# A change to a kernel

A Trainium2 kernel in raw Bass for eight cores. Each change is traced through the code before it is run; then its result is given, and at the end why.

## The inputs

The reference program's inputs, by name, type and shape, before any split over the cores:

~~~text
L0_attn_a_x: float32 [16, 1024, 256]
L0_attn_a_Wq: float32 [256, 128]
L0_attn_a_bq: float32 [128]
L0_attn_a_Wk: float32 [256, 128]
L0_attn_a_bk: float32 [128]
L0_attn_a_Wv: float32 [256, 128]
L0_attn_a_bv: float32 [128]
L0_attn_a_Wg: float32 [256, 128]
L0_attn_a_bg: float32 [128]
L0_attn_a_Wo: float32 [128, 256]
L0_attn_a_bo: float32 [256]
L0_attn_a_gamma: float32 [256]
L0_attn_a_beta: float32 [256]
L0_attn_b_conv_w: float32 [256, 1, 4]
L0_attn_b_conv_b: float32 [256]
L0_attn_b_Win: float32 [256, 80]
L0_attn_b_b_in: float32 [80]
L0_attn_b_Wout: float32 [16, 256]
L0_attn_b_b_out: float32 [256]
L0_attn_b_A_log: float32 [16]
L0_ffn_w_gate: float32 [704, 256]
L0_ffn_w_up: float32 [704, 256]
L0_ffn_w_down: float32 [256, 704]
~~~

## The kernel

This version passes the check below. Parts that the changes do not touch are left out, as marked.

~~~python
from contextlib import ExitStack
import concourse.bass as bass
from concourse import mybir
F32 = mybir.dt.float32
F16 = mybir.dt.float16
BF16 = mybir.dt.bfloat16
I32 = mybir.dt.int32
ALU = mybir.AluOpType
ACT = mybir.ActivationFunctionType
AX_X = mybir.AxisListType.X
P = 128
CORES = 8
QUADRANT = 32
LN_EPS = 1e-5
QBLOCK = 16
# ... lines 16 to 29 left out
class WeightQuantizer:
    GATE, UP, DOWN = range(3)
    def __init__(self, nc, ctx, ident, ident16, w_gate, w_up, w_down, gateT, upT, downT, downT_low, units, floors,
                 peak_bank, turn_banks):
        def sb(name, shape, dtype=F32):
            return ctx.enter_context(nc.sbuf_tensor(f"w_{name}", shape, dtype))
        def sem(name):
            return ctx.enter_context(nc.semaphore(f"w_{name}"))
        self.nc, self.ident, self.ident16 = nc, ident, ident16
        self.w_gate, self.w_up, self.w_down = w_gate, w_up, w_down
        self.gateT, self.upT, self.downT, self.downT_low = gateT, upT, downT, downT_low
        self.units, self.floors = units, floors
# ... lines 42 to 73 left out
    def load_gate(self, sp):
        half, full = P // 2, self.full
# ... lines 76 to 78 left out
        sp.dma_start(gate[0:half, full], self.w_gate[body:self.inter]).then_inc(self.loaded[0], 16)
        sp.dma_start(gate[half:P, full], self.w_up[0:half]).then_inc(self.loaded[0], 16)
# ... lines 81 to 86 left out
    def scales_on_vector(self, dve, j):
        nc = self.nc
        scale, inverse, done = self.blocks(self.scale, j), self.blocks(self.inverse, j), self.SCALE_STEPS * j
        if j == 0:
            nc.vector.tensor_copy(self.ident16[:], self.ident[:]).then_inc(self.peaked, 1)
# ... lines 92 to 100 left out
    def peaks_on_vector(self, dve):
        nc, half = self.nc, P // 2
# ... lines 103 to 112 left out
    def peaks_on_tensor(self, pe):
        pe.wait_ge(self.peaked, self.PEAKED)
        self.nc.tensor.transpose(self.peaks_ps, self.peaks[:], self.ident[:]).then_inc(self.peaks_turned, 1)
# ... lines 116 to 127 left out
    def lifts_on_vector(self, dve):
        nc, unit, inv_unit, units, products, ready = self.nc, self.unit, self.inv_unit, self.units, self.products, self.lift_ready
# ... lines 130 to 132 left out
        nc.vector.memset(self.floors[:, IB:IB + XB], X_LIFT * SCALE_FLOOR).then_inc(ready, 1)
        nc.vector.memset(units[:, 3:4], -0.5).then_inc(ready, 1)
        nc.vector.memset(units[:, 4:5], LN_EPS * X_LIFT ** -2).then_inc(ready, 1)
# ... lines 136 to 138 left out
        nc.vector.tensor_scalar(units[:, 0:1], unit[:, 0:1], 1.0 / (X_LIFT * W_LIFT), None, ALU.mult).then_inc(ready, 1)
        dve.wait_ge(ready, 7)
        nc.vector.tensor_scalar(units[:, 1:2], inv_unit[:, 0:1], -H_LIFT / (X_LIFT * W_LIFT), None, ALU.mult).then_inc(ready, 1)
# ... lines 142 to 190 left out
    def turn_rounds(self):
# ... lines 192 to 194 left out
        for first, count in chunks_of(len(row_tiles), 4):
            for c in range(self.hidden // P):
                turns = [(self.rows(j)[:, m * self.hidden + c * P:m * self.hidden + (c + 1) * P], slice(i * P, (i + 1) * P))
                         for i, (j, m) in enumerate(row_tiles[first:first + count])]
                leaves = []
                for weight, dest, lo, hi in ((self.GATE, self.gateT, 0, edge), (self.UP, self.upT, edge, 2 * edge)):
                    begin, end = max(lo, first * P), min(hi, (first + count) * P)
                    if begin < end:
                        parts = [dest[:, o, c, begin - lo:end - lo] for o in range(2)]
                        leaves.append((weight, slice(begin - first * P, end - first * P), *parts))
                rounds.append((turns, max(j for j, _ in row_tiles[first:first + count]) + 1, leaves))
        D = self.hidden
        for first, count in chunks_of(self.downT.shape[1], 2):
            turns = []
            for c in range(first, first + count):
                at = (c - first) * D
                for i in range(D // P):
                    cols = slice(at + i * P, at + (i + 1) * P)
                    turns.append((self.down[:, i, c * P:(c + 1) * P], cols))
            rounds.append((turns, 3, [(self.DOWN, slice(0, count * D), self.downT[:, first:first + count],
                                       self.downT_low[:, first:first + count])]))
        return rounds
    def highs_through(self, r):
        return sum(len(leaves) for _, _, leaves in self.rounds[:r + 1])
    def lows_through(self, r):
        return self.highs_through(r)
    def bank(self, r):
        return self.turn_banks[:, r % self.turn_banks.shape[1]]
    def shaped(self, ap, like):
        return ap if len(like.shape) == 2 else ap.rearrange("p (a b) -> p a b", b=like.shape[2])
    def turn_on_tensor(self, pe, r):
        turns, jobs, _ = self.rounds[r]
        pe.wait_ge(self.quantized, jobs)
        before = r - self.turn_banks.shape[1]
        if before >= 0:
            pe.wait_ge(self.high_ready, self.highs_through(before))
            pe.wait_ge(self.low_ready, self.lows_through(before))
        for source, cols in turns:
            last = self.nc.tensor.transpose(self.bank(r)[:, cols], source, self.ident[:])
        last.then_inc(self.turned, 1)
    def high_on_scalar(self, act, r):
        act.wait_ge(self.turned, r + 1)
        act.wait_ge(self.lift_ready, self.LIFTED)
        for weight, cols, high, _ in self.rounds[r][2]:
            self.nc.scalar.activation(high, self.shaped(self.bank(r)[:, cols], high), ACT.Identity,
                                      scale=self.lift[:, weight:weight + 1]).then_inc(self.high_ready, 1)
    def low_on_vector(self, dve, r):
        leaves = self.rounds[r][2]
        dve.wait_ge(self.high_ready, self.highs_through(r))
# ... lines 244 to 250 stand in the diff
    G = T * P
    groups = batches * seq // G
    per_batch = seq // G
    DC = D // P
    BASE = 32
    SMALL = 6
# ... lines 257 to 260 left out
    def sb(name, shape):
        return ctx.enter_context(nc.sbuf_tensor(name, shape, F32))
    def sem(name):
        return ctx.enter_context(nc.semaphore(name))
    w_qkg = sb("w_qkg", [P, 3, DC, S])
    w_v = sb("w_v", [P, DC, S])
    w_o = sb("w_o", [P, D])
    b_qkg = sb("b_qkg", [P, 3])
    bv_all = sb("bv_all", [P, S])
    bo_all = sb("bo_all", [P, D])
    gamma_all = sb("gamma_all", [P, D])
    beta_all = sb("beta_all", [P, D])
# ... lines 273 to 280 left out
    norm = sb("norm", [P, T, D])
    residual = sb("residual", [P, 2, T, D])
# ... lines 283 to 287 left out
    masked = sb("masked", [P, SMALL, T, BASE])
    diagonal = sb("diagonal", [P, T, BASE])
    scoresT = sb("scoresT", [P, T, P])
    keys = sb("keys", [P, T, S])
    state = sb("state", [P, 2 * T, S])
    outT = keys[:].rearrange("p t s -> p (t s)")
# ... lines 294 to 299 stand in the diff
    ident_in, masks_in, weights_in, biases_in, bo_in, beta_in, output_in, later_in = (
        sem("ident_in"), sem("masks_in"), sem("a_weights_in"), sem("a_biases_in"), sem("bo_in"), sem("beta_in"),
        sem("a_output_in"), sem("later_in"))
    x_loaded = [sem(f"x_loaded{i}") for i in range(2)]
    constants = sem("a_constants")
    bn_ready, x_stats, x_rstd_ready, norm_ready = sem("bn_ready"), sem("x_stats"), sem("x_rstd_ready"), sem("norm_ready")
# ... lines 306 to 311 left out
    masked_ready, diagonal_ready = sem("masked_ready"), sem("diagonal_ready")
    off_ready, scores_ready = sem("off_ready"), sem("scores_ready")
    keys_done, keys_ready, update_done, state_ready = sem("keys_done"), sem("keys_ready"), sem("update_done"), sem("state_ready")
    out_done, outT_ready, y_done, y_ready = sem("out_done"), sem("outT_ready"), sem("y_done"), sem("y_ready")
# ... lines 316 to 318 left out
    x_view = x_in.rearrange("b (h t p) d -> (b h) p t d", t=T, p=P)
# ... lines 320 to 325 left out
    quantizer = quantizer_of(ctx, update_ps, proj_ps)
    PLACES = 4
    ALL = (0, 1, 2)
    turn_places = [(groups, place) for place in range(PLACES)]
# ... lines 330 to 332 left out
    MIDDLE = 4
    def rounds_at(k, place):
        if (k, place) not in turn_places:
# ... lines 336 to 341 stand in the diff
        return x_res[:, bass.ds(n * T + t, 1), :].rearrange("p o d -> p (o d)")
    def sync(sp):
        def load(n, i):
            sp.dma_start(x_res[:, bass.ds(n * T, T), :], x_view[bass.ds(n, 1)].rearrange("o p t d -> p (o t) d")
                         ).then_inc(x_loaded[i], 16)
        load(0, 0)
        load_ident(sp, ident_in)
        for i, w in enumerate((Wq, Wk, Wg)):
            sp.dma_start(w_qkg[:, i], w.rearrange("(c p) s -> p c s", p=P)).then_inc(weights_in, 16)
        sp.dma_start(w_v[:], Wv.rearrange("(c p) s -> p c s", p=P)).then_inc(weights_in, 16)
        for i, b in enumerate((bq, bk, bg)):
            sp.dma_start(b_qkg[:, i:i + 1], b.rearrange("(p o) -> p o", o=1)).then_inc(biases_in, 16)
        sp.dma_start(bv_all[:], bv.partition_broadcast(P)).then_inc(biases_in, 16)
        sp.dma_start(bo_all[:], bo.partition_broadcast(P)).then_inc(bo_in, 16)
        load(1, 1)
        quantizer.load_gate(sp)
        load_masks(sp, masks_in)
        sp.dma_start(beta_all[:], beta.partition_broadcast(P)).then_inc(beta_in, 16)
        quantizer.load_others(sp)
        sp.dma_start(w_o[:], Wo).then_inc(output_in, 16)
        sp.dma_start(gamma_all[:], gamma.partition_broadcast(P)).then_inc(output_in, 16)
        for pair in range(1, groups // 2):
            for i in range(2):
                sp.wait_ge(x_loaded[i], pair * 16)
# ... lines 366 to 371 stand in the diff
        nc.gpsimd.memset(scoresT[:], 0.0).then_inc(constants, 1)
        pool.wait_ge(constants, 4)
        def add_bo(n, p):
# ... lines 375 to 377 left out
            if n >= 2:
                pool.wait_ge(y_ready, n - 1)
            nc.gpsimd.tensor_tensor(residual[:, p], norm[:], broadcast(bo_all[:].unsqueeze(1), [P, T, D]),
                                    ALU.add).then_inc(bo_ready, 1)
        def add_beta(n):
# ... lines 383 to 385 left out
            xn = x_res[:, bass.ds(n * T, T), :]
            nc.gpsimd.tensor_tensor(xn, xn, broadcast(beta_all[:].unsqueeze(1), [P, T, D]),
                                    ALU.add).then_inc(beta_ready, 1)
        def step(k, p, parts=ALL):
            if k == 0:
                add_bo(k, p)
            if live(k - 1, groups):
# ... lines 393 to 397 left out
            if 1 in parts and live(k - 2, groups):
# ... lines 399 to 408 left out
            if live(k + 1, groups):
# ... lines 410 to 420 left out
            if live(k - 1, groups):
                pool.wait_ge(decay_ready, STEPS * k)
            if k >= 1 and live(k, groups):
# ... lines 424 to 426 left out
            if 2 in parts and live(k - 2, groups):
# ... lines 428 to 430 left out
                nc.gpsimd.tensor_tensor(y[:], y[:], broadcast(gamma_all[:].unsqueeze(1), [P, T, D]),
                                        ALU.mult).then_inc(scaled_ready, 1)
            if k == groups:
                add_beta(groups - 1)
# ... lines 435 to 440 stand in the diff
                    pe.wait_ge(k_ready, n + 1)
                    if n >= 1:
                        pe.wait_ge(masked_ready, n)
            else:
                pe.wait_ge(decay_ready, STEPS * n + HALVES * (i - 1) + half + 1)
            if i == SMALL and half == 0 and n >= 1:
                pe.wait_ge(off_ready, n)
            qn, kn = qk[:, p, 0], qk[:, p, 1]
            for c in range(half * T // HALVES, (half + 1) * T // HALVES):
                if i < SMALL:
                    for b in range(P // BASE):
                        t0 = c * P + b * BASE
                        last = nc.tensor.matmul(
                            small_ps[b * BASE:(b + 1) * BASE, (i * T + c) * BASE:(i * T + c + 1) * BASE],
                            kn[:, t0:t0 + BASE], qn[:, t0:t0 + BASE], start=True, stop=True)
# ... lines 456 to 461 left out
                                                qn[:, c * P + t0:c * P + t0 + m], start=True, stop=True)
            last.then_inc(level_done, 1)
        def y_product(n):
# ... lines 465 to 470 stand in the diff
                last = nc.tensor.matmul(y_ps[:, t // 2, (t % 2) * D:(t % 2 + 1) * D],
                                        outT[:, t * P:(t + 1) * P], w_o[:], start=True, stop=True)
            last.then_inc(y_done, 1)
        def transposes(n, p, c):
            if c == 0:
# ... lines 476 to 478 left out
            for t in range(T):
                last = nc.tensor.transpose(proj_ps[:, c, t * P:(t + 1) * P],
                                           norm[:, t, c * P:(c + 1) * P], ident[:])
# ... lines 482 to 494 left out
        def turn(k, place):
            for i in rounds_at(k, place):
                if i == 0:
                    pe.wait_ge(k_ready, groups)
                    pe.wait_ge(g_ready, groups)
                    pe.wait_ge(v_ready, groups)
                quantizer.turn_on_tensor(pe, i)
        def step(k, p, parts=ALL):
# ... lines 503 to 508 stand in the diff
                level(n, r, 0, 1)
                level(n, r, 1, 0)
                level(n, r, 1, 1)
            if k == 2:
                quantizer.powers_on_tensor(pe)
            if 0 in parts and live(k - 2, groups):
                y_product(k - 2)
            for i in range(2, 8):
                if a and i in (3, 4):
                    transposes(k, p, i - 3)
                for half in range(HALVES):
                    if b:
                        level(n, r, i, half)
                    if a and i == 5:
                        project(2, 1, half, g_done)
                    if a and i == 6:
                        if half == 0:
                            pe.wait_ge(q_ready, k + 1)
                        v_product((2 * half, 2 * half + 1), k, half == 1)
# ... lines 528 to 534 left out
                            pe.wait_ge(normT_ready, DC * k + c + 1)
                            project(0, 2, c, q_done)
                        for c in range(DC):
                            project(1, 0, c, k_done)
# ... lines 539 to 544 stand in the diff
                for c in range(T):
# ... lines 546 to 557 stand in the diff
                    out = out_ps[:, c * P:(c + 1) * P]
                    last = nc.tensor.matmul(out, v[:, r, c], scoresT[:, c], start=True, stop=first)
                    if not first:
                        pe.wait_ge(state_ready, T * n + c)
# ... lines 562 to 564 left out
            if k == 1:
                pe.wait_ge(state_ready, T)
                quantizer.peaks_on_tensor(pe)
        return step
    def scalar(act):
# ... lines 570 to 574 left out
        def step(k, p, parts=ALL):
            if 0 in parts and live(k - 2, groups):
# ... lines 577 to 580 left out
            if live(k, groups):
# ... lines 582 to 607 left out
            if 2 in parts and live(k - 2, groups):
# ... lines 609 to 635 left out
    def vector(dve):
        def decay(n, p, i, half):
            cols = G // HALVES
            here = slice(half * cols, (half + 1) * cols)
            if i == 0:
                dve.wait_ge(level_done, LEVELS * n + half + 1)
# ... lines 642 to 652 left out
            dve.wait_ge(level_done, LEVELS * n + HALVES * i + half + 1)
            dve.wait_ge(decay_ready, STEPS * n + HALVES * (i - 1) + half + 1)
            if i == 7 and half == 0 and n >= 1:
                dve.wait_ge(state_ready, T * n)
# ... lines 657 to 660 left out
        def step(k, p, parts=ALL):
# ... lines 662 to 686 left out
            if c:
# ... lines 688 to 691 left out
                nc.vector.tensor_tensor(y[:], y_ps[:].rearrange("p b (t d) -> p (b t) d", d=D), residual[:, p],
                                        ALU.add).then_inc(y_ready, 1)
                dve.wait_ge(y_ready, k - 1)
# ... lines 695 to 734 left out
            if b:
                dve.wait_ge(level_done, LEVELS * n + HALVES * SMALL)
# ... lines 737 to 740 left out
                nc.vector.tensor_tensor(
                    masked[:], small_ps[:, 0:SMALL * T * BASE].rearrange("p (l t e) -> p l t e", l=SMALL, t=T),
                    broadcast(level_masks[:].unsqueeze(2), [P, SMALL, T, BASE]), ALU.mult).then_inc(masked_ready, 1)
# ... lines 744 to 752 left out
            if live(k, groups):
# ... lines 754 to 758 left out
            if b:
                dve.wait_ge(update_done, n + 1)
                dve.wait_ge(decay_ready, STEPS * n + STEPS)
                for t in range(T):
                    update = update_ps[:, t * S:(t + 1) * S]
                    leaving = state[:, (r * T + t + 1) % (2 * T)]
                    if n >= 1 or t:
                        dve.wait_ge(state_ready, T * n + t)
# ... lines 767 to 771 left out
                    last.then_inc(state_ready, 1)
# ... lines 773 to 776 left out
    programs.ALL, programs.groups, programs.group_tiles, programs.quantizer = ALL, groups, T, quantizer
    programs.later_in, programs.later_loads = later_in, later_loads
    programs.x1_ready, programs.y_ready = x1_ready, y_ready
    programs.masked_ready, programs.off_ready = masked_ready, off_ready
    return programs
class StateSpaceWeights:
    KINDS = 3
    def __init__(self, nc, ctx, conv_w, Win, A_log, Wout):
        def sb(what, shape):
            return ctx.enter_context(nc.sbuf_tensor(f"s_{what}", shape, F32))
        D, self.taps = conv_w.shape[0], conv_w.shape[2]
        self.N = A_log.shape[0]
        self.DC = D // P
        self.E = (Win.shape[1] - self.N) // 2 // self.N
        self.rows = (self.KINDS - 1) * QUADRANT + self.N
        assert self.E == 2
        self.w_in, self.w_mean = sb("w_in", [P, self.DC, Win.shape[1]]), sb("w_mean", [P, self.DC, self.rows])
# ... lines 794 to 796 left out
        self.w_out = sb("w_out", [self.N + 1, D])
        self.loads = 6 + self.DC + self.E
    def load(self, sp, loaded, conv_w, conv_b, Win, b_in, Wout, b_out, A_log):
# ... lines 800 to 804 left out
        for i in range(E):
            sp.dma_start(self.b_pair[:, 0, i:i + 1], b_in[0:N].rearrange("(n o) -> n o", o=1)).then_inc(loaded, 16)
        sp.dma_start(self.b_pair[:, 1:], b_in[N:].rearrange("(k n e) -> n k e", n=N, e=E)).then_inc(loaded, 16)
# ... lines 808 to 814 stand in the diff
    half = inter // 2
    XB, HB = D // QBLOCK, inter // QBLOCK
    B = HB + XB
    W = inter + D
# ... lines 819 to 823 left out
    BANK = banks.shape[2]
# ... lines 825 to 829 left out
    N, TAPS, rows = ssm.N, ssm.taps, ssm.rows
    LEFT = (TAPS - 1) // 2
    RIGHT = TAPS - 1 - LEFT
    per_seq = seq // P
    sequences = tiles // per_seq
    HALF = seq // 2
    per_half = HALF // P
    FLAT = 1e-4
    DELTA, B_ROWS, C_ROWS = (slice(kind * QUADRANT, kind * QUADRANT + N) for kind in range(3))
# ... lines 839 to 847 left out
    def sb(what, shape, dtype=F32):
        return ctx.enter_context(nc.sbuf_tensor(f"f_{what}", shape, dtype))
    def sem(what):
        return ctx.enter_context(nc.semaphore(f"f_{what}"))
    row_sum, mean, squares = sb("row_sum", [P, 2]), sb("mean", [P, 2]), sb("squares", [P, 2])
    rstd, shift, unused = sb("rstd", [P, 2]), sb("shift", [P, 2]), sb("unused", [P, 2, D])
    root = sb("root", [P, 2])
    minus_half, eps = units[:, 3:4], units[:, 4:5]
    t_all, magic, total = sb("t", [P, 2, W]), sb("magic", [P, W]), sb("total", [P, W])
    on_grid = sb("on_grid", [P, W], F16)
    scale, inverse = sb("scale", [P, 2, B]), sb("inverse", [P, B])
    high, low = sb("high", [P, 2, B, 2], BF16), sb("low", [P, 2, B, 2], F16)
    parts = sb("parts", [P, 2, 2, W], F16)
    xT = sb("xT", [P, 2, 2 * DC, P], F16)
    hT_two = (sb("hT", [P, HC, P], F16),
              before.quantizer.magic[:, 0:HC * P // 2].bitcast(F16).rearrange("p (c t) -> p c t", t=P))
    silu = sb("silu", [P, 2, inter])
# ... lines 865 to 871 stand in the diff
    s_bn, s_mv, s_rstd = sb("s_bn", [P, 6]), sb("s_mv", [P, 2, 2]), sb("s_rstd", [P, 2])
    s_shift = sb("s_shift", [P, 2])
    s_eps, s_minus_one = sb("s_eps", [P, 1]), sb("s_minus_one", [P, 1])
    s_norm = sb("s_norm", [P, 2, D])
    s_normT = sb("s_normT", [P, sequences, DC, LEFT + seq + RIGHT])
    s_conv = sb("s_conv", [P, 2, DC, HALF])
    soft, decay, taylor, b_bar = (before.quantizer.w[0:N, i * HALF:(i + 1) * HALF] for i in range(4))
    state = before.quantizer.w[0:N, 4 * HALF:6 * HALF].rearrange("n (h l) -> n h l", h=2)
    gated = sb("gated", [N + 1, HALF])
    a, flat, a_neg, a_inv, a_flat, not_flat = (sb(w, [N, 1]) for w in ("a", "flat", "a_neg", "a_inv", "a_flat", "not_flat"))
    square_scale, square_bias, flat_rest = sb("square_scale", [N, 1]), sb("square_bias", [N, 1]), sb("flat_rest", [N, 1])
    b_neg, decay_bias = sb("b_neg", [N, 1]), sb("decay_bias", [N, 1])
    s_ps, pair_ps = banks[0:rows, 3], banks[:, 4].rearrange("p (t d) -> p t d", t=2)
    sum_ready, mean_ready, squares_ready, var_ready, root_ready, shift_ready, norm_ready = (
        sem("sum_ready"), sem("mean_ready"), sem("squares_ready"), sem("var_ready"), sem("root_ready"),
        sem("shift_ready"), sem("norm_ready"))
    peaks, scale_ready, inverse_ready = sem("peaks"), sem("scale_ready"), sem("inverse_ready")
    high_ready, split_ready = sem("high_ready"), sem("split_ready")
# ... lines 890 to 901 left out
        sem("s_T_done"), sem("s_normT_ready"), sem("tap_ready"), sem("conv_step"))
    projected, evacuated, exp_ready, log_ready, soft_ready, decay_ready, taylor_ready = (
        sem("projected"), sem("evacuated"), sem("exp_ready"), sem("log_ready"), sem("soft_ready"),
# ... lines 905 to 910 stand in the diff
    FOLDS = (TAPS - 1) * DC
    SCAN_STEPS = 4
    def live(n):
# ... lines 914 to 920 left out
    def wait_some(eng, semaphore, count):
        if count > 0:
            eng.wait_ge(semaphore, count)
    def tile_of(n):
        return n if n < tiles else n - tiles - GAP
    def x_tile(i):
        return x_res[:, i, :]
# ... lines 928 to 944 left out
    def sync(sp):
        for j in range(tiles // STORE):
            sp.wait_ge(y_added, tiles + j * STORE + STORE)
            sp.dma_start(out_view[j], x_res[:, j * STORE:(j + 1) * STORE, :]).then_inc(stored, 16)
        sp.wait_ge(stored, 16 * (tiles // STORE))
    def gpsimd(pool):
# ... lines 951 to 953 left out
        nc.gpsimd.memset(s_normT[:, :, :, LEFT + seq:], 0.0).then_inc(s_cleared, 1)
        nc.gpsimd.memset(s_conv[:, 1, :, HALF - 1:], 0.0).then_inc(s_cleared, 1)
        nc.gpsimd.memset(gated[:], 1.0).then_inc(s_cleared, 1)
        nc.gpsimd.memset(ssm.w_mean[:], 0.0).then_inc(s_cleared, 1)
        pool.wait_ge(s_cleared, CLEARED)
        def feed_forward(k):
            p = k % 2
            if slot_live(k):
                blocks, t = slot_blocks(k), by_block(t_all[:, p, slot_cols(k)])
                count = blocks.stop - blocks.start
                pool.wait_ge(inverse_ready, slots_through(k))
                nc.gpsimd.tensor_tensor(t, t, broadcast(inverse[:, blocks].unsqueeze(2), [P, count, QBLOCK]),
                                        ALU.mult).then_inc(t_ready, 1)
                pool.wait_ge(high_ready, slots_through(k))
                nc.gpsimd.tensor_tensor(low[:, p, blocks], broadcast(scale[:, p, blocks].unsqueeze(2), [P, count, 2]),
# ... lines 969 to 989 left out
        def step(k):
            if k == span[0]:
                pool.wait_ge(before.quantizer.lift_ready, before.quantizer.LIFTED)
# ... lines 993 to 995 left out
    def tensor(pe):
        def transpose_h(n, first, last_chunk):
            sides = parts[:, (n + H_BEHIND) % 2]
            for c in range(first, min(last_chunk, 2 * whole)):
                o, at = c // whole, c % whole * P
                last = nc.tensor.transpose(hT_ps[:, c - first], sides[:, o, at:at + P], ident16[:])
            if last_chunk == HC:
                for o in range(2):
                    last = nc.tensor.transpose(hT_ps[o * rest:(o + 1) * rest, HC - 1 - first], sides[:, o, whole * P:inter],
                                               ident16[:])
            last.then_inc(hT_done, 1)
        def transpose_x(n):
            sides = parts[:, n % 2]
            for c in range(2 * DC):
                first = inter + c % DC * P
                last = nc.tensor.transpose(xT_ps[:, c], sides[:, c // DC, first:first + P], ident16[:])
# ... lines 1012 to 1018 left out
        def feed_forward(k):
            x, h = k - 2, k - 5
            if x == 0:
                pe.wait_ge(before.masked_ready, before.groups)
# ... lines 1023 to 1028 stand in the diff
                wait_some(pe, xT_ready, through(x - 1))
                wait_some(pe, s_normT_ready, heads_before(k))
                transpose_x(x)
            if live(h):
# ... lines 1033 to 1038 stand in the diff
                wait_some(pe, h_ready, through(x - 1))
                state_space_transpose(k)
# ... lines 1041 to 1053 stand in the diff
                passes = ([(hT[:, o * whole + c], downT[:, c]) for o in range(2) for c in range(whole)]
                          + [(hT[:, 2 * whole], downT[:, whole])]
                          + [(hT[:, c], downT_low[:, c]) for c in range(whole)]
                          + [(hT[0:rest, 2 * whole], downT_low[0:rest, whole])])
                for j, (part, w) in enumerate(passes):
                    last = nc.tensor.matmul(y_ps, part, w, start=j == 0, stop=j == len(passes) - 1)
# ... lines 1060 to 1062 left out
        def state_space_pair(k):
            if k in PAIR_STEP:
# ... lines 1065 to 1067 left out
                for t in range(2):
                    first = ((j % PAIRS) * 2 + t) * P
                    last = nc.tensor.matmul(pair_ps[:, t], gated[:, first:first + P], ssm.w_out[:],
                                            start=True, stop=True)
                last.then_inc(pair_done, 1)
        def state_space_transpose(k):
            i = head_tile(k, 1)
            if i is not None:
# ... lines 1076 to 1078 left out
                for c in range(DC):
                    last = nc.tensor.transpose(s_T_ps[:, c], s_norm[:, i % 2, c * P:(c + 1) * P], ident[:])
                last.then_inc(s_T_done, 1)
        def state_space_project(k):
            if k in PROJECT_STEP:
                u = PROJECT_STEP.index(k)
                if u == 0:
                    pe.wait_ge(s_w_ready, 1)
                    pe.wait_ge(before.y_ready, before.groups)
                pe.wait_ge(conv_step, FOLDS * (u + 1))
                wait_some(pe, gated_ready, u)
                for c in range(DC):
                    last = nc.tensor.matmul(s_ps, ssm.w_mean[:, c], s_conv[:, u % 2, c],
# ... lines 1092 to 1096 left out
    def scalar(act):
        def feed_forward(k):
# ... lines 1099 to 1123 left out
            if live(n):
                act.wait_ge(sum_ready, through(n))
                nc.scalar.activation(mean[:, p:p + 1], row_sum[:, p:p + 1], ACT.Identity,
                                     scale=1.0 / D).then_inc(mean_ready, 1)
            state_space_decays(k)
            n = k - 2
            if live(n):
                act.wait_ge(gate_done, through(n))
                wait_some(act, h_ready, through(n - 2))
                nc.scalar.activation(silu[:, p], gate_ps, ACT.Silu, scale=units[:, 0:1]).then_inc(silu_ready, 1)
# ... lines 1134 to 1156 left out
            if live(n):
                act.wait_ge(squares_ready, through(n))
                nc.scalar.activation(root[:, p:p + 1], squares[:, p:p + 1], ACT.Identity, bias=eps,
                                     scale=X_LIFT ** -2 / D).then_inc(var_ready, 1)
        def row_sums(n):
            if live(n):
                if n < tiles:
                    act.wait_ge(before.x1_ready, n // before.group_tiles + 1)
# ... lines 1165 to 1177 left out
        def state_space_projections(k):
            if k in LOG_STEP:
# ... lines 1180 to 1183 left out
                nc.scalar.activation(soft, s_ps[DELTA], ACT.Abs, bias=ssm.b_mean[:, 0:1]).then_inc(evacuated, 1)
# ... lines 1185 to 1201 left out
        def first_tap(k):
            if k in TAP_STEP:
# ... lines 1204 to 1207 left out
                for c in range(DC):
                    nc.scalar.activation(s_conv[:, h, c, 0:cols], s_normT[:, s, c, h * HALF:h * HALF + cols], ACT.Identity,
                                         scale=ssm.tap[:, c, 0:1], bias=ssm.conv_b[:, c:c + 1]).then_inc(tap_ready, 1)
# ... lines 1211 to 1218 left out
        def step(k):
            if k == span[0]:
                act.wait_ge(before.later_in, before.later_loads)
                nc.scalar.activation(a[:], ssm.a_log[:], ACT.Exp).then_inc(s_a_ready, 1)
# ... lines 1223 to 1226 left out
    def vector(dve):
        def weights():
            dve.wait_ge(before.later_in, before.later_loads)
            dve.wait_ge(s_cleared, CLEARED)
            nc.vector.tensor_copy(ssm.w_mean[:, :, DELTA], ssm.w_in[:, :, 0:N]).then_inc(s_w_step, 1)
# ... lines 1232 to 1239 left out
            nc.vector.tensor_tensor(ssm.b_mean[:], ssm.b_pair[:, :, 0], ssm.b_pair[:, :, 1], ALU.add).then_inc(s_w_step, 1)
            dve.wait_ge(s_w_step, W_STEPS)
            nc.vector.tensor_scalar(ssm.b_mean[:], ssm.b_mean[:], 1.0 / ssm.E, None, ALU.mult).then_inc(s_w_ready, 1)
# ... lines 1243 to 1265 left out
        def feed_forward(k):
            p, r = k % 2, 1 - k % 2
            t, before = t_all[:, p], t_all[:, r]
# ... lines 1269 to 1328 left out
            if late:
# ... lines 1330 to 1333 left out
                shape = [P, past_s.stop - past_s.start, QBLOCK // 2, 2]
# ... lines 1335 to 1342 left out
        def fold_taps(k):
            if k in PROJECT_STEP:
# ... lines 1345 to 1347 left out
                for tap in range(1, TAPS):
                    for c in range(DC):
                        wait_some(dve, conv_step, FOLDS * u + (tap - 2) * DC + c + 1)
                        sums = s_conv[:, h, c, 0:cols]
                        nc.vector.scalar_tensor_tensor(sums, s_normT[:, s, c, h * HALF + tap:h * HALF + tap + cols],
                                                       ssm.tap[:, c, tap:tap + 1], sums, ALU.mult, ALU.add).then_inc(conv_step, 1)
# ... lines 1354 to 1358 left out
        def scan(k):
            if k in SCAN_STEP:
# ... lines 1361 to 1366 left out
                nc.vector.scalar_tensor_tensor(b_bar, s_ps[B_ROWS], ssm.b_mean[:, 1:2], b_bar,
                                               ALU.add, ALU.mult).then_inc(scan_step, 1)
                dve.wait_ge(scan_step, done + 3)
                before = state[:, 0, HALF - 1:HALF] if u % 2 else 0.0
                nc.vector.tensor_tensor_scan(state[:, u % 2], decay, b_bar, before, ALU.mult, ALU.add).then_inc(scan_step, 1)
                dve.wait_ge(scan_step, done + 4)
                wait_some(dve, pair_done, PAIRS * u)
                nc.vector.scalar_tensor_tensor(gated[0:N], s_ps[C_ROWS], ssm.b_mean[:, 2:3], state[:, u % 2],
# ... lines 1375 to 1384 left out
def hybrid_block(nc, inputs, level_masks_in, ident_in, out):
    x = inputs["L0_attn_a_x"]
    batches, seq, D = x.shape
    tiles = batches * seq // P
    inter = inputs["L0_ffn_w_gate"].shape[0]
    out_view = out.rearrange("b (h t p) d -> (b h) p t d", t=2, p=P)
    with ExitStack() as ctx:
# ... lines 1392 to 1397 stand in the diff
        downT_low = ctx.enter_context(nc.sbuf_tensor("downT_low", [P, -(-inter // P), D], F16))
        units = ctx.enter_context(nc.sbuf_tensor("units", [P, 5], F32))
        floors = ctx.enter_context(nc.sbuf_tensor("floors", [P, (inter + D) // QBLOCK], F32))
        level_masks = ctx.enter_context(nc.sbuf_tensor("level_masks_sb", list(level_masks_in.shape), F32))
        conv_w, conv_b, Win, b_in, Wout, b_out, A_log = (
            inputs["L0_attn_b_" + w] for w in ("conv_w", "conv_b", "Win", "b_in", "Wout", "b_out", "A_log"))
        ssm = StateSpaceWeights(nc, ctx, conv_w, Win, A_log, Wout)
        parts = (gateT, upT, downT, downT_low, units, floors)
        def quantizer_of(inner, peak_bank, turn_banks):
            return WeightQuantizer(nc, inner, ident, ident16, inputs["L0_ffn_w_gate"], inputs["L0_ffn_w_up"],
                                   inputs["L0_ffn_w_down"], *parts, peak_bank, turn_banks)
        def load_ident(sp, loaded):
            sp.dma_start(ident[:], ident_in).then_inc(loaded, 16)
        def load_masks(sp, loaded):
            sp.dma_start(level_masks[:], level_masks_in).then_inc(loaded, 16)
        def load_state_space(sp, loaded):
# ... lines 1414 to 1422 stand in the diff
        turns = [("attention", k, attention.ALL) for k in range(first, last - 2)]
        for k in range(fill, drain + 1):
            turns += [("attention", *late[i]) for i, before in enumerate(BEFORE) if before == k - fill]
            turns.append(("layers", k, None))
        def run(attend, forward):
            for layer, k, parts in turns:
                if layer == "attention":
                    attend(k, k % 2, parts)
                else:
                    forward(k)
        with nc.Block() as block:
            @block.sync
            def _(sp):
                attention.sync(sp)
                layers.sync(sp)
            @block.gpsimd
            def _(pool):
                run(attention.gpsimd(pool), layers.gpsimd(pool))
            @block.tensor
            def _(pe):
                run(attention.tensor(pe), layers.tensor(pe))
            @block.scalar
            def _(act):
                run(attention.scalar(act), layers.scalar(act))
            @block.vector
            def _(dve):
                run(attention.vector(dve), layers.vector(dve))
# ... lines 1450 to 1456 left out
def kernel(**inputs):
# ... lines 1458 to 1466 left out
    per_core = x.shape[0] // CORES
    for name in inputs:
        shape = (per_core,) + x.shape[1:] if name == x_name else arrays[name].shape
        args[name] = nc.dram_tensor(name, shape, F32, kind="ExternalInput").ap()
    arrays["level_masks"], arrays["identity"] = level_mask_table(), np.eye(P, dtype=np.float32)
    consts = [nc.dram_tensor(n, arrays[n].shape, F32, kind="ExternalInput").ap() for n in ("level_masks", "identity")]
    out = nc.dram_tensor("out", args[x_name].shape, F32, kind="ExternalOutput").ap()
# ... lines 1474 to 1477 left out
~~~

## The check

Each version is built for the chip and then run in the instruction-level simulator with its race detector on. The run must end, and the outputs must be finite and agree with the reference within bounds. A version can fail by a data race, a semaphore race, a deadlock, NaN or inf, wrong values, a read of memory that it has not written, or a refusal by the build. The simulator fills memory that was never written with NaN and refuses most reads of bytes that still belong to an earlier tile.

## Change 1, to the kernel above

~~~diff
--- before.py
+++ after.py
@@ -244,7 +244,10 @@
         for weight, cols, high, low in leaves:
             self.nc.vector.scalar_tensor_tensor(low, self.shaped(self.bank(r)[:, cols], high), self.lift[:, weight:weight + 1], high,
                                                 ALU.mult, ALU.subtract).then_inc(self.low_ready, 1)
-def gated_attention(nc, ctx, banks, ident, level_masks, load_ident, load_masks, load_state_space, later_loads, quantizer_of, x_in, x_res, Wq, bq, Wk, bk, Wv, bv, Wg, bg, Wo, bo, gamma, beta):
+def idle_products(nc, zeros, out, count):
+    for _ in range(count):
+        nc.tensor.matmul(out, zeros[:, 0:P], zeros[:], start=True, stop=True)
+def gated_attention(nc, ctx, banks, zeros, ident, level_masks, load_ident, load_masks, load_state_space, later_loads, quantizer_of, x_in, x_res, Wq, bq, Wk, bk, Wv, bv, Wg, bg, Wo, bo, gamma, beta):
     batches, seq, D = x_in.shape
     S = Wq.shape[1]
     T = 4
@@ -294,6 +297,8 @@
     y = sb("y", [P, T, D])
     small_ps = banks[:, 0:2].rearrange("p b c -> p (b c)")
     off_ps = banks[:, 2].rearrange("p (t c) -> p t c", t=T)
+    idle_ps = small_ps[:, SMALL * T * BASE:]
+    zeros_ready = sem("zeros_ready")
     y_ps, proj_ps = banks[:, 3:5], banks[:, 5:8]
     keys_ps = out_ps = y_ps[:, 0, :]
     update_ps = y_ps[:, 1, :]
@@ -336,6 +341,10 @@
             return ()
         i = turn_places.index((k, place))
         return range(i * rounds // len(turn_places), (i + 1) * rounds // len(turn_places))
+    START_IDLE = 56
+    LEVEL_IDLE = {(0, 1, 0): 16, (0, 5, 0): 20, (0, 7, 1): 4, (1, 7, 1): 4, (2, 7, 1): 4,
+                  (3, 5, 0): 10, (3, 6, 1): 10, (3, 7, 1): 6}
+    KEYS_IDLE, TURNED_IDLE, SCORES_IDLE, OUT_IDLE = [3, 3, 3, 12], 4, [4, 4, 4, 1], [0, 0, 0, 14]
     span = (-1, groups + 2)
     WEIGHTS, BIASES, OUTPUT = 16 * 4, 16 * 4, 16 * 2
     def tile(n, t):
@@ -366,6 +375,7 @@
                 load(pair * 2 + i, i)
         load_state_space(sp, later_in)
     def gpsimd(pool):
+        nc.gpsimd.memset(zeros[:], 0.0).then_inc(zeros_ready, 1)
         nc.gpsimd.memset(minus_half[:], -0.5).then_inc(constants, 1)
         nc.gpsimd.memset(eps[:], LN_EPS).then_inc(constants, 1)
         nc.gpsimd.memset(minus_one[:], -1.0).then_inc(constants, 1)
@@ -435,6 +445,7 @@
         return step
     def tensor(pe):
         def level(n, p, i, half):
+            idle_products(nc, zeros, idle_ps, LEVEL_IDLE.get((n, i, half), 0))
             if i == 0:
                 if half == 0:
                     pe.wait_ge(q_ready, n + 1)
@@ -465,6 +476,7 @@
             if n == 0:
                 pe.wait_ge(output_in, OUTPUT)
                 pe.wait_ge(quantizer.lift_ready, 1)
+            idle_products(nc, zeros, idle_ps, OUT_IDLE[n])
             pe.wait_ge(outT_ready, n + 1)
             pe.wait_ge(state_ready, T * n + T)
             for t in range(T):
@@ -503,6 +515,8 @@
             a, b = live(k, groups), live(k - 1, groups)
             n, r = k - 1, 1 - p
             if k == 0:
+                pe.wait_ge(zeros_ready, 1)
+                idle_products(nc, zeros, idle_ps, START_IDLE)
                 pe.wait_ge(ident_in, 16)
             if b:
                 level(n, r, 0, 0)
@@ -539,6 +553,7 @@
                 if i >= 8 - PLACES:
                     turn(k, i - 8 + PLACES)
             if b:
+                idle_products(nc, zeros, idle_ps, KEYS_IDLE[n])
                 pe.wait_ge(decay_ready, STEPS * n + STEPS)
                 if n >= 1:
                     pe.wait_ge(y_ready, n)
@@ -546,12 +561,14 @@
                     last = nc.tensor.transpose(keys_ps[:, c * P:(c + 1) * P], qk[:, r, 1, c * P:(c + 1) * P], ident[:])
                 last.then_inc(keys_done, 1)
             if b:
+                idle_products(nc, zeros, idle_ps, TURNED_IDLE)
                 pe.wait_ge(keys_ready, n + 1)
                 for c in range(T):
                     last = nc.tensor.matmul(update_ps[:, c * S:(c + 1) * S], keys[:, c], v[:, r, c],
                                             start=True, stop=True)
                 last.then_inc(update_done, 1)
             if b:
+                idle_products(nc, zeros, idle_ps, SCORES_IDLE[n])
                 pe.wait_ge(scores_ready, n + 1)
                 for c in range(T):
                     first = r == 0 and c == 0
@@ -808,7 +825,7 @@
         sp.dma_start(self.a_log[:], A_log.rearrange("(n o) -> n o", o=1)).then_inc(loaded, 16)
         sp.dma_start(self.w_out[0:N], Wout).then_inc(loaded, 16)
         sp.dma_start(self.w_out[N:N + 1], b_out.rearrange("(o d) -> o d", o=1)).then_inc(loaded, 16)
-def feed_forwards_and_state_space(nc, ctx, banks, before, ident, ident16, x_res, gateT, upT, downT, downT_low, units, floors, ssm, seq, out_view):
+def feed_forwards_and_state_space(nc, ctx, banks, zeros, before, ident, ident16, x_res, gateT, upT, downT, downT_low, units, floors, ssm, seq, out_view):
     tiles, D = x_res.shape[1], x_res.shape[2]
     inter = gateT.shape[3]
     DC = D // P
@@ -865,7 +882,7 @@
     both_ps = banks[:, 0:3].rearrange("p b c -> p (b c)")
     gate_ps, up_ps = both_ps[:, 0:inter], both_ps[:, 3 * BANK - inter:3 * BANK]
     hT_ps = banks[:, 7].bitcast(F16).rearrange("p (c t) -> p c t", t=P)
-    y_ps = banks[:, 6, 0:D]
+    y_ps, idle_ps = banks[:, 6, 0:D], banks[:, 6, D:2 * D]
     xT_s_ps = banks[:, 5]
     xT_ps = xT_s_ps[:, 0:DC * P].bitcast(F16).rearrange("p (c t) -> p c t", t=P)
     s_T_ps = xT_s_ps[:, DC * P:2 * DC * P].rearrange("p (c t) -> p c t", t=P)
@@ -905,6 +922,11 @@
         sem("decay_ready"), sem("taylor_ready"))
     scan_step, gated_ready, pair_done, pair_added = (
         sem("scan_step"), sem("gated_ready"), sem("pair_done"), sem("pair_added"))
+    PARTS_IDLE = {3: 8, 18: 12}
+    GATE_IDLE = {0: 4, 1: 18, 2: 7, 10: 6, 12: 12, 13: 9, 14: 10, 19: 4, 20: 34, 21: 26, 22: 4, 24: 9, 25: 12}
+    NORM_IDLE = {16: 12, 17: 5, 18: 2}
+    FIRST_H_IDLE = {16: 3, 17: 3, 18: 10, 35: 7, 36: 7, 37: 7}
+    LAST_H_IDLE = {16: 5, 17: 5, 18: 3, 35: 3, 36: 4, 37: 3}
     span = (-3, turns + Y_BEHIND - 1)
     CLEARED = 7
     W_STEPS, A_STEPS, BIAS_STEPS = 5, 11, 3
@@ -1023,6 +1045,7 @@
                 pe.wait_ge(before.off_ready, before.groups)
                 pe.wait_ge(before.quantizer.high_ready, before.quantizer.highs_through(before.quantizer.last))
                 pe.wait_ge(before.quantizer.low_ready, before.quantizer.lows_through(before.quantizer.last))
+            idle_products(nc, zeros, idle_ps, PARTS_IDLE.get(x, 0))
             if slot_live(x):
                 pe.wait_ge(parts_ready, slots_through(x))
             if live(x):
@@ -1033,6 +1056,7 @@
                 wait_some(pe, hT_ready, 2 * through(h - 1))
                 transpose_h(h, 0, HT_FIRST)
             if live(x):
+                idle_products(nc, zeros, idle_ps, GATE_IDLE.get(x, 0))
                 pe.wait_ge(xT_ready, through(x))
                 wait_some(pe, silu_ready, through(x - 1))
                 project(x, gateT, gate_ps, 0, BANK)
@@ -1041,13 +1065,16 @@
                 project(x, gateT, gate_ps, BANK, inter)
                 project(x, upT, up_ps, 0, edge).then_inc(gate_done, 1)
             else:
+                idle_products(nc, zeros, idle_ps, NORM_IDLE.get(x, 0))
                 state_space_transpose(k)
             if live(h):
+                idle_products(nc, zeros, idle_ps, FIRST_H_IDLE.get(x, 0))
                 pe.wait_ge(hT_ready, 2 * through(h) - 1)
                 transpose_h(h, HT_FIRST, HC)
             if live(x):
                 project(x, upT, up_ps, edge, inter).then_inc(up_done, 1)
             if live(h):
+                idle_products(nc, zeros, idle_ps, LAST_H_IDLE.get(x, 0))
                 pe.wait_ge(hT_ready, 2 * through(h))
                 wait_some(pe, y_added, through(h - 1))
                 hT = hT_two[h % 2]
@@ -1392,6 +1419,7 @@
         x_res = ctx.enter_context(nc.sbuf_tensor("x_res", [P, tiles, D], F32))
         ident = ctx.enter_context(nc.sbuf_tensor("ident_sb", [P, P], F32))
         ident16 = ctx.enter_context(nc.sbuf_tensor("ident16", [P, P], F16))
+        zeros = ctx.enter_context(nc.sbuf_tensor("zeros", [P, 2 * P], F16))
         gateT = ctx.enter_context(nc.sbuf_tensor("gateT", [P, 2, D // P, inter], F16))
         upT = ctx.enter_context(nc.sbuf_tensor("upT", [P, 2, D // P, inter], F16))
         downT = ctx.enter_context(nc.sbuf_tensor("downT", [P, -(-inter // P), D], F16))
@@ -1414,9 +1442,9 @@
             ssm.load(sp, loaded, conv_w, conv_b, Win, b_in, Wout, b_out, A_log)
         banks = ctx.enter_context(nc.psum_tensor("banks", [P, 8, 512], F32))
         attention = gated_attention(
-            nc, ctx, banks, ident, level_masks, load_ident, load_masks, load_state_space, 16 * ssm.loads, quantizer_of, x, x_res,
+            nc, ctx, banks, zeros, ident, level_masks, load_ident, load_masks, load_state_space, 16 * ssm.loads, quantizer_of, x, x_res,
             *(inputs["L0_attn_a_" + w] for w in ("Wq", "bq", "Wk", "bk", "Wv", "bv", "Wg", "bg", "Wo", "bo", "gamma", "beta")))
-        layers = feed_forwards_and_state_space(nc, ctx, banks, attention, ident, ident16, x_res, *parts, ssm, seq, out_view)
+        layers = feed_forwards_and_state_space(nc, ctx, banks, zeros, attention, ident, ident16, x_res, *parts, ssm, seq, out_view)
         (first, last), (fill, drain) = attention.span, layers.span
         BEFORE = (1, 4, 5, 6, 7)
         late = [(last - 2, attention.ALL), *((last - 1, (part,)) for part in attention.ALL), (last, attention.ALL)]
~~~

### Trace

1. Inventory of the hunks.
- `idle_products` is added: `count` matmuls from `zeros` into `out`, each `start=True, stop=True`. `gated_attention` gains `zeros`.
- Attention `idle_ps = small_ps[:, SMALL * T * BASE:]` and semaphore `zeros_ready` are added.
- Tables `START_IDLE`, `LEVEL_IDLE`, `KEYS_IDLE`, `TURNED_IDLE`, `SCORES_IDLE`, `OUT_IDLE` are added.
- GpSimd gains `memset(zeros[:], 0.0)` as its first instruction, with an increment of `zeros_ready`.
- TensorE gains idle calls in `level`, in `y_product`, at `k == 0`, and before the keys, update and output products.
- `feed_forwards_and_state_space` gains `zeros` and `idle_ps = banks[:, 6, D:2 * D]`, five tables, and idle calls in `feed_forward`.
- `hybrid_block` allocates `zeros` as `[P, 2 * P]` F16 and passes it on.

2. Shapes and legality. `zeros[:, 0:P]` is a 128x128 stationary operand and `zeros[:]` a 128x256 moving one, both F16 in SBUF, so each output is 128x256 fp32. `small_ps` is banks 0 and 1, 1024 columns; `SMALL * T * BASE` is 6*4*32 = 768. The attention target is columns 768 to 1023, which is 256 columns, all in bank 1. In the second half the bank has 512 columns and `y_ps` is `[0:D]`; with D = 256 the target is the other half of bank 6. D = 256 agrees with `y_ps[:, t // 2, (t % 2) * D:(t % 2 + 1) * D]` on 512-column banks. Each output stays in one bank and the operands are legal.

3. Are `zeros` written before the first read? The writer is the first GpSimd instruction. TensorE runs `pe.wait_ge(zeros_ready, 1)` at `k == 0` before `START_IDLE`. Step k = -1 has `b` false, and `y_product` needs `k - 2` live, so no idle call comes earlier. One increment meets a threshold of 1, from one source only. That wait closes it. SBUF grows by 512 bytes per partition; the total cannot be formed from the printed lines.

4. Table indices. `KEYS_IDLE[n]`, `SCORES_IDLE[n]` and `OUT_IDLE[n]` have four entries. The table keys and the 14 idle products for n = 3 suggest groups = 4, so n runs 0 to 3. In range. The idle calls contain no wait and no increment, so no threshold moves and no cycle of waits is added.

5. Could the start flag ruin a partial sum? The Trainium skill's PSUM page says that a first matmul clears the written-bits of the whole bank on the quadrants it touches, not the data. In bank 1 the visible small-level products are each `start=True, stop=True`, so none needs earlier bits. In bank 6 the `passes` loop accumulates with no idle call inside it; `LAST_H_IDLE` comes before it. No sum is broken, and nothing printed reads what the idle products write.

6. Disjoint columns are not enough, however. The same page says that two engines at one bank and quadrant at once collide, disjoint columns included. So the readers of banks 1 and 6 matter. Bank 1 first: VectorE reads `small_ps[:, 0:SMALL * T * BASE]`, columns 0 to 767, thus bank 1 columns 512 to 767, after `dve.wait_ge(level_done, LEVELS * n + HALVES * SMALL)`, which is level 5 half 1. It then increments `masked_ready`.

7. Which idle calls follow that level? With HALVES = 2, `LEVEL_IDLE` has (3, 6, 1): 10 and (n, 7, 1) entries, and then the keys, turned and scores idles come. TensorE waits for `masked_ready` only in level 0 of the next n, `pe.wait_ge(masked_ready, n)`, or, after the last n, at `x == 0` of the second half. The call for (3, 6, 1) is at the top of `level`, before its wait. The last decay wait before it is that of (3, 6, 0): HALVES*5 + 0 + 1 = 11 steps, the first half of decay 5. Could that order the masked read? Only if VectorE issues the read before that decay half; lines 695 to 734 are left out. This is a strong suspicion but not closed by printed lines. For (0, 7, 1), the preceding wait is 13 steps, and the answer again depends on where the left-out decays stand.

8. The early bank 1 calls differ. `START_IDLE`, (0, 1, 0) and (0, 5, 0) precede any masked read. (3, 5, 0) follows `pe.wait_ge(masked_ready, 3)` in level (3, 0, 1) or (3, 0, 0), so the reads of n = 0 to 2 are over. These are ordered. The 14 of `OUT_IDLE[3]` come after the `scores_ready` wait of n = 3; its producer is left out.

9. Bank 6 in the second half. In step k, x = k - 2 and h = k - 5. The y product of h writes `y_ps`, and the guard that lets it be overwritten is `wait_some(pe, y_added, through(h - 1))`, just before the next product. So the reader of y(h - 1) may still be at bank 6 at every point of step k before that wait.

10. Middle trip, x = 18: k = 20, h = 15. The tables' `NORM_IDLE` keys 16 to 18 lie in the branch where x is not live, which fits 16 tiles and a gap of three. Step 19 (h = 14) ends its feed-forward part with the passes for y(14) into bank 6. In step 20 the `x == 0` waits do not apply, and `idle_products(nc, zeros, idle_ps, PARTS_IDLE.get(x, 0))` issues 12 matmuls into bank 6 before the wait for `parts_ready`. No printed wait lies between y(14) and these writes. The engine that evacuates y(14) starts as y(14) completes, the very time of the idle writes.

11. Do transitive orders rescue it? State-space work in step 19 may stand between, but its printed waits name `s_w_ready`, `y_ready`, `conv_step` and `gated_ready`, none of them the evacuation of y(14). The deciding `y_added` wait comes only after all of `PARTS_IDLE`, `NORM_IDLE`, `FIRST_H_IDLE` and `LAST_H_IDLE` in the step. An engine's in-order queue does not order TensorE against a reader on another engine. This is an unordered write and read of bank 6 on all four quadrants.

12. More places of the same kind. `GATE_IDLE` at x = 10, 12, 13, 14 has h = 7, 9, 10, 11, each with y(h - 1) possibly unread. `LAST_H_IDLE` at x = 16 to 18 and 35 to 37 stands right above the `y_added` wait. At x = 0 to 2 no y exists, and at x = 3, h = 0, so those calls are harmless.

13. Weighing. The passing code keeps engines apart per bank: `gate_done` is raised only after the first part of `up_ps`, which shares a bank with gate, is written. The idle writes ignore that for banks 1 and 6. Values would stay finite, since nothing reads what the idle products write, and no wait is lost. A PSUM bank conflict is forecast, in bank 1 against the masked read if the left-out decays do not order it, else in bank 6 against the evacuation of y. What could save the version is ordering in left-out lines.

Verdict before the run: it fails with a data race (chance of passing: 17 in 100).

### Result

The version failed with a data race.

~~~text
PsumBankConflict: PSUM bank conflict (core 0): DVE READ(banks) and the earlier PE WRITE(banks) both use PSUM bank 1, partitions 0-31, and nothing orders them: the earlier instruction is PE instruction #251 and engine DVE is only synchronized with PE instructions through #248.
Prior Instruction I-960 :  PE Matmult out=[dt.float32@banks_set+768:[[4096, 128], [1, 256]]] in=[dt.float16@zeros_set:[[256, 128], [1, 256]], dt.float16@zeros_set:[[256, 128], [1, 128]]] start_tensor_calc=True stop_tensor_calc=True tile_size=(128, 128) tile_position=(0, 0) 
Current Instruction I-5730 : DVE TensorTensor wait:S[masks_in]>=16 out=[dt.float32@masked_set:[[768, 128], [1, 768]]] in=[dt.float32@banks_set:[[4096, 128], [1, 768]], dt.float32@level_masks_sb_set:[[192, 128], [32, 6], [0, 4], [1, 32]]] op=AluOpType.mult  update:S[masked_ready]++1
~~~

## Trying a fix

VectorE's masked read spans banks 0 and 1; PE #251 writes columns 768 to 1023 of bank 1. The shapes suggest 78 TensorE instructions at `k == 0` and 170 at `k == 1` through level (0, 7, 1). Then #248 likely ends that level and #251 is the third of `KEYS_IDLE[0]`, unlike the level calls step 7 suspects. TensorE waits for this `masked_ready` only in the next n, so the keys idles need count n + 1 first; waiting in a level could deadlock. Steps 9 to 12 found the same slip in bank 6. There, bank 0 is TensorE's own after the `silu_ready` wait, or after the last `h_ready` where x is not live. A `y_added` wait moved far up could close a cycle through left-out lines.

~~~diff
--- before.py
+++ after.py
@@ -554,4 +554,5 @@
                     turn(k, i - 8 + PLACES)
             if b:
+                pe.wait_ge(masked_ready, n + 1)
                 idle_products(nc, zeros, idle_ps, KEYS_IDLE[n])
                 pe.wait_ge(decay_ready, STEPS * n + STEPS)
@@ -884,4 +885,5 @@
     hT_ps = banks[:, 7].bitcast(F16).rearrange("p (c t) -> p c t", t=P)
     y_ps, idle_ps = banks[:, 6, 0:D], banks[:, 6, D:2 * D]
+    gate_idle_ps = banks[:, 0, 0:2 * P]
     xT_s_ps = banks[:, 5]
     xT_ps = xT_s_ps[:, 0:DC * P].bitcast(F16).rearrange("p (c t) -> p c t", t=P)
@@ -1046,5 +1048,5 @@
                 pe.wait_ge(before.quantizer.high_ready, before.quantizer.highs_through(before.quantizer.last))
                 pe.wait_ge(before.quantizer.low_ready, before.quantizer.lows_through(before.quantizer.last))
-            idle_products(nc, zeros, idle_ps, PARTS_IDLE.get(x, 0))
+            idle_products(nc, zeros, idle_ps if live(x) else gate_idle_ps, PARTS_IDLE.get(x, 0))
             if slot_live(x):
                 pe.wait_ge(parts_ready, slots_through(x))
@@ -1057,7 +1059,7 @@
                 transpose_h(h, 0, HT_FIRST)
             if live(x):
-                idle_products(nc, zeros, idle_ps, GATE_IDLE.get(x, 0))
+                wait_some(pe, silu_ready, through(x - 1))
+                idle_products(nc, zeros, gate_idle_ps, GATE_IDLE.get(x, 0))
                 pe.wait_ge(xT_ready, through(x))
-                wait_some(pe, silu_ready, through(x - 1))
                 project(x, gateT, gate_ps, 0, BANK)
                 wait_some(pe, h_ready, through(x - 1))
@@ -1066,8 +1068,10 @@
                 project(x, upT, up_ps, 0, edge).then_inc(gate_done, 1)
             else:
-                idle_products(nc, zeros, idle_ps, NORM_IDLE.get(x, 0))
+                if live(x - 1):
+                    wait_some(pe, h_ready, through(x - 1))
+                idle_products(nc, zeros, gate_idle_ps, NORM_IDLE.get(x, 0))
                 state_space_transpose(k)
             if live(h):
-                idle_products(nc, zeros, idle_ps, FIRST_H_IDLE.get(x, 0))
+                idle_products(nc, zeros, gate_idle_ps, FIRST_H_IDLE.get(x, 0))
                 pe.wait_ge(hT_ready, 2 * through(h) - 1)
                 transpose_h(h, HT_FIRST, HC)
@@ -1075,5 +1079,5 @@
                 project(x, upT, up_ps, edge, inter).then_inc(up_done, 1)
             if live(h):
-                idle_products(nc, zeros, idle_ps, LAST_H_IDLE.get(x, 0))
+                idle_products(nc, zeros, gate_idle_ps, LAST_H_IDLE.get(x, 0))
                 pe.wait_ge(hT_ready, 2 * through(h))
                 wait_some(pe, y_added, through(h - 1))
~~~

The keys idles follow the masked read, and later idles of that step inherit the order. In the second half bank 0 is written only where the gate product may write it, or after both gate and up values are consumed. At x = 3 bank 6 has no y reader yet. No space is added. The risks are a left-out decay order that leaves the level idles racing, and a cycle through the `h_ready` wait at x = 16 or 35. Chance of passing: 76 in 100.

The patched version passed the check.

The pass confirms that the keys call was the site: its new wait is the only added order in the attention half, and the level idles stay in bank 1 unreported. The bank 6 hunks were not tested alone, and nothing was run on a chip. The instruction counts rest on left-out lines, as the try says with "likely". The patch cures the reported pair. It gives up filling the time before the masked read with keys idles, and some before `silu_ready`.

## Why change 1 failed

The deciding rule is the one of the PSUM page in the Trainium skill: two engines may not use one bank and quadrant at once, disjoint columns included. Before the change, the next printed TensorE write to bank 1 after the masked read stood behind `pe.wait_ge(masked_ready, n)` in level 0 of the next group or, after the last group, behind `pe.wait_ge(before.masked_ready, before.groups)`. The change put idle products into bank 1 ahead of that wait, with nothing to order them with the read.

A chip would be harmed whenever the two overlap: that page measured this kind of pair raising PSUM_COLLISION, with colliding reads mostly wrong.

The trace in hindsight. Step 6 decided it by applying the collision rule to disjoint columns of bank 1, and step 7 placed the missing `masked_ready` wait.

Step 7 left open where the masked read stands among the decays, and weighed the level calls before the keys call. It asked only whether the read comes before the idle writes; a read that follows a wait for a later level is ordered after that level's idle products just as well. The patched version leaves the level calls as they were, in bank 1 and with no new wait, and passes; so they were ordered with the read, and the unordered calls began at the keys idles.

The second suspected fault, bank 6 against the evacuation of y, was never run by itself, and its reader stands in left-out lines. The patched version avoids it: from x = 10 on, every idle product of the second half goes to bank 0.

To carry over. When filler matmuls are given spare columns of a PSUM bank, list every other engine's access to that bank and quadrant, and check that a wait orders each one with the filler, however disjoint the columns are.
